# A change to a kernel

A Trainium2 kernel in raw Bass. Each change is traced through the code before it is run; then its result is given, and at the end why.

## The inputs

From the reference program:

~~~python
kernel_name = 'mk_gps_d2_gnn_r16_c71a63'
~~~

The reference program's inputs, by name, type and shape:

~~~text
x: float32 [625, 512]
src: int32 [20000]
dst: int32 [20000]
edge_weight: float32 [20000]
L0_gnn_weight: float32 [512, 512]
L0_mix_Wq: float32 [512, 512]
L0_mix_bq: float32 [512]
L0_mix_Wk: float32 [512, 512]
L0_mix_bk: float32 [512]
L0_mix_Wv: float32 [512, 512]
L0_mix_bv: float32 [512]
L0_mix_Wp: float32 [512, 512]
L0_mix_bp: float32 [512]
L0_ffn_ln1_g: float32 [512]
L0_ffn_ln1_b: float32 [512]
L0_ffn_Wq: float32 [512, 512]
L0_ffn_bq: float32 [512]
L0_ffn_Wk: float32 [512, 512]
L0_ffn_bk: float32 [512]
L0_ffn_Wv: float32 [512, 512]
L0_ffn_bv: float32 [512]
L0_ffn_Wo: float32 [512, 512]
L0_ffn_bo: float32 [512]
L0_ffn_gate_W: float32 [512, 8]
L0_ffn_gate_b: float32 [8]
L0_ffn_W1: float32 [8, 512, 2048]
L0_ffn_b1: float32 [8, 2048]
L0_ffn_W2: float32 [8, 2048, 512]
L0_ffn_b2: float32 [8, 512]
L1_gnn_Wq: float32 [2, 512, 512]
L1_gnn_bq: float32 [2, 512]
L1_gnn_Wk: float32 [2, 512, 512]
L1_gnn_Wv: float32 [2, 512, 512]
L1_gnn_Wo: float32 [2, 512, 512]
L1_gnn_bo: float32 [2, 512]
L1_gnn_W1: float32 [2, 128, 512]
L1_gnn_b1: float32 [2, 128]
L1_gnn_W2: float32 [2, 512, 128]
L1_gnn_b2: float32 [2, 512]
L1_gnn_g1: float32 [2, 512]
L1_gnn_beta1: float32 [2, 512]
L1_gnn_g2: float32 [2, 512]
L1_gnn_beta2: float32 [2, 512]
L1_gnn_ln_g: float32 [512]
L1_gnn_ln_b: float32 [512]
L1_mix_qkv_weight: float32 [1536, 512]
L1_mix_proj_weight: float32 [512, 512]
L1_mix_proj_bias: float32 [512]
L1_ffn_Wg: float32 [512, 8]
L1_ffn_W1: float32 [8, 512, 128]
L1_ffn_b1: float32 [8, 128]
L1_ffn_W2: float32 [8, 128, 512]
L1_ffn_b2: float32 [8, 512]
~~~

## The kernel

This version passes the check below. Parts that the changes do not touch are left out, as marked.

~~~python
from contextlib import ExitStack
import concourse.bass as bass
from concourse import mybir
F32 = mybir.dt.float32
BF16 = mybir.dt.bfloat16
FP16 = mybir.dt.float16
I32 = mybir.dt.int32
U32 = mybir.dt.uint32
ALU = mybir.AluOpType
ACT = mybir.ActivationFunctionType
AX = mybir.AxisListType.X
N = 625
D = 512
P = 128
KC = D // P
NC = 5
NP = N // NC
EDGES = 20000
ET = EDGES // NP
GT = 4
EG = ET // GT
EX = 8
FF = 2048
FC = FF // P
TT = 64
MAXT = (N + EX * (TT - 1)) // TT
KT = -(-N // TT)
F1 = 128
HD = 64
PAIRS = D // (2 * HD)
ASCALE = HD ** -0.5
HALF = [(0, 313), (313, 312)]
WIDE = [(0, 512), (512, 113)]
NO_EDGE = 1.0e30
EPS = 1e-5
COLS = {}
_n = 0
for _name, _w in [("mix_bq", 4), ("ffn_bq", 4), ("ffn_bk", 4)] + [
        (f"{v}{l}", w) for l in range(2) for v, w in
        [("bq", 4), ("bo", 4), ("b1", 1), ("b2", 4), ("g1", 4), ("beta1", 4), ("g2", 4), ("beta2", 4)]] + [
# ... lines 41 to 43 left out
NCOL = _n
ROWS = {n: i for i, n in enumerate(
    ["mix_bk", "mix_bv", "mix_bp", "ffn_bv", "ffn_bo", "ln1_g", "ln1_b", "ln_g", "ln_b", "proj_b"])}
RING = [("gnnW", "hp"), ("mixWq", "mq"), ("mixWk", "mk"), ("mixWv", "mv"), ("mixWp", "mp"), ("ffnWo", "ao"),
        ("gnnWo0", "wo0"), ("m1k", "nk"), ("gnnWo1", "wo1"), ("m1v", "nv"), ("m1q", "nq"), ("m1p", "np")]
STAGES = [
# ... lines 50 to 59 left out
UNIT = []
FIRST = {}
COUNT = {s: k for s, k, _ in STAGES}
# ... lines 63 to 65 left out
def freed_count(engine, unit):
    return sum(e == engine for e in UNIT[:unit + 1])
def build(nc, ins, out):
    ctx = ExitStack()
    with ctx:
        def sem(name):
            return ctx.enter_context(nc.semaphore(name))
        def sb(name, shape, dt=F32):
            return ctx.enter_context(nc.sbuf_tensor(name, shape, dt))
        xres = sb("xres", [NP, NC, D])
# ... lines 76 to 78 left out
        rows = sb("rows", [NP, len(ROWS), D])
        gate_b = sb("gate_b", [NP, EX])
        onesf = sb("onesf", [P, P])
        upper = sb("upper", [NP, NP])
        twos = sb("twos", [EX, NP])
        b2rows = sb("b2rows", [EX, D])
        gateW = sb("gateW", [P, KC, EX])
        gateW1 = sb("gateW1", [P, KC, EX])
        ffW1 = sb("ffW1", [P, KC, F1])
        ffW2 = sb("ffW2", [P, D])
        small = sb("small", [P, 640])
        idx = sb("idx", [NP, NC], U32)
        bounds = sb("bounds", [1, 2, EX], I32)
        tiles = sb("tiles", [1, 3, EX], I32)
        AR = 8192 + 30901
        arena = sb("arena", [P, AR])
        def at(off, p, *dims):
            n = 1
            for d in dims:
                n *= d
            v = arena[0:p, off:off + n]
            if len(dims) == 2:
                return v.rearrange("p (a b) -> p a b", b=dims[1])
            if len(dims) == 3:
                return v.rearrange("p (a b c) -> p a b c", b=dims[1], c=dims[2])
            return v
# ... lines 105 to 107 left out
        o_A = o_N + 3 * NC * D
        o_M = o_A + 8500
        ring = [at(o_ring + i * KC * D, P, KC, D) for i in range(2)]
        T1, T2, T3 = [at(o_T + i * KC * N, P, KC, N) for i in range(3)]
        N1, N2, N3 = [at(o_N + i * NC * D, NP, NC, D) for i in range(3)]
# ... lines 113 to 115 left out
        WT = at(o_T + KC * N, NP, NC, N)
        oa = [o_A]
        def take(p, *dims, dt=F32):
            n = 1
            for d in dims:
                n *= d
            w = n if dt in (F32, I32) else (n + 1) // 2
            v = arena[0:p, oa[0]:oa[0] + w]
            oa[0] += w
            assert oa[0] <= o_M
            if dt != F32:
                v = v.bitcast(dt)[:, 0:n]
            if len(dims) == 2:
                return v.rearrange("p (a b) -> p a b", b=dims[1])
            if len(dims) == 3:
                return v.rearrange("p (a b c) -> p a b c", b=dims[1], c=dims[2])
            return v
# ... lines 133 to 151 left out
        PT = take(NP, 2 * NC, 2 * NP)
        oa[0] = o_A
        fm = take(P, 4, D)
        bd = take(P, KC, 132)
        mz = take(NP, 2, 8)
        hid = at(o_A, P, N)
        EW1 = [at(0, P, KC, FF), at(o_ring + 8192, P, KC, FF)]
        EW2 = [at(o_ring, P, FC, D), at(o_ring + 16384, P, FC, D)]
        o_E = o_ring + 3 * 8192
        xs = at(o_E, TT, D)
        xsT = at(o_E + 1024, P, KC, TT)
        hT = at(o_E + 1280, P, FC, TT)
        hs = at(o_E + 2304, P, FF // 2)
# ... lines 165 to 172 left out
        PB = take(P, 2, N)
        hb = take(P, 4, 320)
        h1T = at(o_T + KC * N, P, EX, N)
        psum = ctx.enter_context(nc.psum_tensor("psum", [P, 8 * 512], F32))
        def bank(b, p, w, off=0):
            return psum[0:p, 512 * b + off:512 * b + off + w]
        xs_dram = nc.dram_tensor("token_rows", [(MAXT + 2) * TT, D], F32, kind="Internal").ap()
        ys_dram = nc.dram_tensor("expert_rows", [MAXT * TT, D], F32, kind="Internal").ap()
        unit_full, freed_a, freed_v = sem("unit_full"), sem("freed_a"), sem("freed_v")
        ld_edges, ld_x, ld_const = sem("ld_edges"), sem("ld_x"), sem("ld_const")
        ld_ring = [sem(f"ld_ring{i}") for i in range(2)]
        ld_ff = sem("ld_ff")
        consts = sem("consts")
        dve, actc = sem("dve"), sem("actc")
        ln_var, ln_sd, ln_out = sem("ln_var"), sem("ln_sd"), sem("ln_out")
# ... lines 188 to 197 left out
        A = []
# ... lines 199 to 202 left out
        gates_ready, slots_ready, scattered, zero_rows = (
            sem("gates_ready"), sem("slots_ready"), sem("scattered"), sem("zero_rows"))
        gathered = [sem(f"gathered{c}") for c in range(NC)]
        M = {n: sem(f"moe_{n}") for n in (
# ... lines 207 to 213 left out
        def full(eng, stage, i):
            eng.wait_ge(unit_full, FIRST[stage] + i % COUNT[stage] + 1)
        def stage_out(eng, stage, upto=None):
            last = FIRST[stage] + (COUNT[stage] if upto is None else upto) - 1
            for e, s in (("a", freed_a), ("v", freed_v)):
                if e in UNIT[FIRST[stage]:last + 1]:
                    eng.wait_ge(s, freed_count(e, last))
        def unit_bank(stage, i):
            return (FIRST[stage] + i) % 8
        def out_sem(stage, i):
            return freed_a if UNIT[FIRST[stage] + i] == "a" else freed_v
# ... lines 225 to 229 left out
        def _(sp):
            sp.dma_start(srci, ins["src"]).then_inc(ld_edges, 16)
            sp.dma_start(dsti, ins["dst"]).then_inc(ld_edges, 16)
            sp.dma_start(wgt, ins["edge_w"]).then_inc(ld_edges, 16)
            sp.dma_start(xres[:], ins["x"]).then_inc(ld_x, 16)
            sp.dma_start(ring[0], ins["gnnW"]).then_inc(ld_ring[0], 16)
            sp.dma_start(ring[1], ins["mixWq"]).then_inc(ld_ring[1], 16)
            sp.dma_start(cols[:], ins["cols"]).then_inc(ld_const, 16)
            sp.dma_start(rows[:], ins["rows"].partition_broadcast(NP)).then_inc(ld_const, 16)
            sp.dma_start(gate_b[:], ins["gate_b"].partition_broadcast(NP)).then_inc(ld_const, 16)
            sp.dma_start(b2rows[:], ins["l1_b2"]).then_inc(ld_const, 16)
            sp.dma_start(gateW[:], ins["gateW"]).then_inc(ld_const, 16)
            sp.dma_start(gateW1[:], ins["gateW1"]).then_inc(ld_const, 16)
            sp.dma_start(EW1[0], ins["moeW1"][0]).then_inc(M["first0"], 16)
            def ring_load(n):
                full(sp, RING[n - 2][1], -1)
                sp.dma_start(ring[n % 2], ins[RING[n][0]]).then_inc(ld_ring[n % 2], 16)
            def attention_loads(a, name, between=lambda: None):
                s = A[a]
                def load(i):
                    sp.dma_start(aw[:, 0:2], ins[name][i][:, 0:2]).then_inc(s["wqk"], 16)
                    sp.dma_start(aw[:, 2:3], ins[name][i][:, 2:3]).then_inc(s["wv"], 16)
                load(0)
                between()
                with sp.Fori(0, PAIRS - 1) as i:
                    sp.wait_ge(s["k"], i + 1)
                    sp.wait_ge(s["v"], i + 1)
                    load(i + 1)
# ... lines 258 to 263 left out
            def first_weights(buf, expert):
                sp.dma_start(EW1[buf], ins["moeW1"][expert]).then_inc(M[f"first{buf}"], 16)
            def second_weights(buf, expert):
                sp.dma_start(EW2[buf], ins["moeW2"][expert]).then_inc(M[f"second{buf}"], 16)
                for q in range(2):
                    sp.dma_start(eb2[buf][q * TT:(q + 1) * TT, :],
                                 ins["moe_b2"][expert, q * (D // 2):(q + 1) * (D // 2)].partition_broadcast(TT)
                                 ).then_inc(M[f"second{buf}"], 16)
# ... lines 272 to 287 left out
            def ff_loads(l):
                sp.dma_start(ffW1[:], ins[f"ffW1_{l}"]).then_inc(ld_ff, 16)
                sp.dma_start(ffW2[:], ins[f"ffW2_{l}"]).then_inc(ld_ff, 16)
            def later_loads():
                for n in range(6, 8):
                    ring_load(n)
                ff_loads(0)
                sp.dma_start(l1W1, ins["l1W1"]).then_inc(l1w, 16)
                sp.dma_start(l1W2, ins["l1W2"]).then_inc(l1w, 16)
            attention_loads(1, "att1", later_loads)
            ring_load(8)
# ... lines 299 to 306 left out
            sp.wait_ge(x_done, NC)
            sp.dma_start(out, xres[:]).then_inc(stored, 16)
            sp.wait_ge(stored, 16)
        @block.gpsimd
        def _(pool):
            pool.iota(iota_src[:, 0:N], [[1, N]], base=0, channel_multiplier=0,
                      allow_small_or_imprecise_dtypes=True).then_inc(consts, 1)
            pool.iota(iota_dst[:, 0:NP], [[1, NP]], base=0, channel_multiplier=0,
                      allow_small_or_imprecise_dtypes=True).then_inc(consts, 1)
            pool.iota(iota_g[:, 0, :], [[1, EG]], base=1, channel_multiplier=0,
                      allow_small_or_imprecise_dtypes=True).then_inc(consts, 1)
            pool.iota(iota_g[:, 1, :], [[-1, EG]], base=EG, channel_multiplier=0,
                      allow_small_or_imprecise_dtypes=True).then_inc(consts, 1)
            pool.memset(onesf[:], 1.0).then_inc(consts, 1)
            pool.memset(zero_bf, 0.0).then_inc(consts, 1)
            pool.memset(twos[:], 2.0).then_inc(consts, 1)
            pool.memset(ident[:], 0.0).then_inc(consts, 1)
            pool.memset(zero_rows_sb, 0.0).then_inc(consts, 1)
            pool.wait_ge(consts, 9)
            pool.affine_select(out=ident[:], in_=ident[:], compare_op=ALU.not_equal, fill=1.0, base=0,
                               pattern=[[-1, P]], channel_multiplier=1).then_inc(consts, 1)
            pool.affine_select(out=upper[:], in_=onesf[0:NP, 0:NP], compare_op=ALU.is_gt, fill=0.0, base=0,
                               pattern=[[1, NP]], channel_multiplier=-1).then_inc(consts, 1)
            for t in range(MAXT + 2):
                pool.dma_start(xs_dram[t * TT:(t + 1) * TT, :], zero_rows_sb).then_inc(
# ... lines 332 to 366 left out
        def _(pe):
            def take_bank(stage, i):
                n = FIRST[stage] + i
                if n >= 8:
                    e = UNIT[n - 8]
                    pe.wait_ge(freed_a if e == "a" else freed_v, freed_count(e, n - 8))
                return n % 8
            def rows_to_cols(stage, src, ready):
                for c in range(NC):
                    ready(c)
                    b = take_bank(stage, c)
                    for k in range(KC):
                        mm = pe.transpose(bank(b, P, NP, NP * k), src[:, c, k * P:(k + 1) * P], ident[0:NP, 0:NP])
                    mm.then_inc(unit_full, 1)
            def ring_ready(n):
                pe.wait_ge(ld_ring[n % 2], 16 * (n // 2 + 1))
            def product_rows(stage, srcT, n):
                ring_ready(n)
                for c in range(NC):
                    b = take_bank(stage, c)
                    for k in range(KC):
                        mm = pe.matmul(bank(b, NP, D), srcT[:, k, c * NP:(c + 1) * NP], ring[n % 2][:, k, :],
                                       start=(k == 0), stop=(k == KC - 1))
                    mm.then_inc(unit_full, 1)
            def product_cols(stage, srcT, n):
                ring_ready(n)
                for m in range(KC):
                    for h, (o, w) in enumerate(HALF):
                        b = take_bank(stage, 2 * m + h)
                        for k in range(KC):
                            mm = pe.matmul(bank(b, P, w), ring[n % 2][:, k, m * P:(m + 1) * P],
                                           srcT[:, k, o:o + w], start=(k == 0), stop=(k == KC - 1))
                        mm.then_inc(unit_full, 1)
            pe.wait_ge(consts, 11)
            pe.wait_ge(chunk_ind, 1)
            for h in range(2):
                pe.matmul(bank(h, 1, 400), onesf[0:NP, 0:1],
                          ind2.rearrange("p c t -> p (c t)")[:, 400 * h:400 * h + 400],
                          start=True, stop=True).then_inc(range_full, 1)
            pe.wait_ge(range_ready, 1)
            for c in range(NC):
# ... lines 408 to 435 left out
            for s in range(NC):
                for h in range(2):
                    b = take_bank("WT", 2 * s + h)
                    for c in (range(4) if h == 0 else [4]):
                        mm = pe.transpose(bank(b, NP, NP, NP * (c % 4)), Wrows[:, c, s * NP:(s + 1) * NP],
                                          ident[0:NP, 0:NP])
                    mm.then_inc(unit_full, 1)
            stage_out(pe, "WT")
            for c in range(NC):
                b = take_bank("agg", c)
                for s in range(NC):
                    mm = pe.matmul(bank(b, NP, D), WT[:, s, c * NP:(c + 1) * NP], N2[:, s, :],
                                   start=(s == 0), stop=(s == NC - 1))
                mm.then_inc(unit_full, 1)
            product_cols("mq", T1, 1)
            product_rows("mk", T1, 2)
            product_rows("mv", T1, 3)
            def key_values(stage, kr, vr):
                for m in range(KC):
                    b = take_bank(stage, m)
                    for c in range(NC):
                        pe.matmul(bank(b, P, P), kr[:, c, m * P:(m + 1) * P], vr[:, c, m * P:(m + 1) * P],
                                  start=(c == 0), stop=(c == NC - 1))
                    for c in range(NC):
                        mm = pe.matmul(bank(b, P, 1, P), kr[:, c, m * P:(m + 1) * P], onesf[0:NP, 0:1],
                                       start=(c == 0), stop=(c == NC - 1))
                    mm.then_inc(unit_full, 1)
            def query_products(stage, qT, w):
                for c in range(NC):
                    for h in range(2):
                        b = take_bank(stage, 2 * c + h)
                        for m in (2 * h, 2 * h + 1):
                            mm = pe.matmul(bank(b, NP, w, w * (m % 2)), qT[:, m, c * NP:(c + 1) * NP],
                                           bd[:, m, 0:w], start=True, stop=True)
                        mm.then_inc(unit_full, 1)
            stage_out(pe, "mk")
            stage_out(pe, "mv")
# ... lines 473 to 480 left out
            stage_out(pe, "yT")
            def attention(a, srcT):
                s = A[a]
                pe.nop().then_inc(s["ctx"], 1)
                def projection(w, i):
                    for h, (o, n) in enumerate(WIDE):
                        for k in range(KC):
                            mm = pe.matmul(bank(2 * w + h, P, n), aw[:, w, k, :], srcT[:, k, o:o + n],
                                           start=(k == 0), stop=(k == KC - 1))
                    mm.then_inc(s["qk"[w]], 1)
                def scores(i, t):
                    c, hh = divmod(t, 2)
                    if t < 2:
                        pe.wait_ge(s["qc"], i + 1)
                        pe.wait_ge(s["kc"], i + 1)
                    else:
                        pe.wait_ge(s["exp"], i * 10 + t - 1)
                    for h, (o, n) in enumerate(WIDE):
                        mm = pe.matmul(bank(2 * (t % 2) + h, NP, n), qt[hh * HD:(hh + 1) * HD, c * NP:(c + 1) * NP],
                                       kt[hh * HD:(hh + 1) * HD, o:o + n], start=True, stop=True)
                    mm.then_inc(s["score"], 1)
                def values(i):
                    pe.wait_ge(s["wv"], i * 16 + 16)
                    for c in range(NC):
                        for k in range(KC):
                            mm = pe.matmul(bank(4, NP, P, P * c), srcT[:, k, c * NP:(c + 1) * NP], aw[:, 2, k, :],
                                           start=(k == 0), stop=(k == KC - 1))
                    mm.then_inc(s["v"], 1)
                def turned(i, t):
                    c, hh = divmod(t, 2)
                    pe.wait_ge(s["prob"], i * 10 + t + 1)
                    if t == 0:
                        pe.wait_ge(s["vc"], i + 1)
                    for j in range(NC):
                        b, o = (4 + hh, NP * j) if j < 4 else (6, NP * hh)
                        mm = pe.matmul(bank(b, NP, NP, o), Pr[:, t % 2, j * NP:(j + 1) * NP], diag[:, t % 2, :],
                                       start=True, stop=True)
                    mm.then_inc(s["pT"], 1)
                def context(i, c):
                    pe.wait_ge(s["pTc"], i * 15 + 3 * c + 3)
                    pe.wait_ge(s["ctx"], i * 5 + c + 1)
                    for j in range(NC):
                        for hh in range(2):
                            mm = pe.matmul(psum[hh * HD:(hh + 1) * HD, 7 * 512:7 * 512 + NP],
                                           vv[:, j, hh * HD:(hh + 1) * HD],
                                           PT[:, c % 2 * NC + j, hh * NP:(hh + 1) * NP],
                                           start=(j == 0), stop=(j == NC - 1))
                    mm.then_inc(s["av"], 1)
# ... lines 529 to 557 left out
            rows_to_cols("tT", N3, lambda c: pe.wait_ge(ln_out, 2 * NC + c + 1))
            stage_out(pe, "tT")
            def gates(stage, srcT, W):
                b = take_bank(stage, 0)
                for c in range(NC):
                    for k in range(KC):
                        mm = pe.matmul(bank(b, NP, EX, EX * c), srcT[:, k, c * NP:(c + 1) * NP], W[:, k, :],
                                       start=(k == 0), stop=(k == KC - 1))
                mm.then_inc(unit_full, 1)
            pe.wait_ge(ld_const, 16 * 6)
            gates("gate0", T3, gateW)
            pe.wait_ge(gates_ready, 1)
            b = take_bank("rank", 0)
            onehot = small[0:NP, 200:240].rearrange("p (c e) -> p c e", e=EX)
            for c in range(NC + 1):
                for s in range(min(c + 1, NC)):
                    mm = pe.matmul(bank(b, NP, EX, EX * c), upper[:] if s == c else onesf[0:NP, 0:NP],
                                   onehot[:, s, :], start=(s == 0), stop=(s == min(c, NC - 1)))
            mm.then_inc(unit_full, 1)
            pe.wait_ge(slots_ready, 1)
            pe.nop().then_inc(M["y"], 1)
            def tile_columns(n):
                pe.wait_ge(M["xs"], n * 16 + 16)
                pe.matmul(bank(5, P, TT), xs[:, 0:P], ident[0:TT, 0:TT], start=True, stop=True)
                for k4 in range(1, KC):
                    mm = pe.transpose(bank(5, P, TT, TT * k4), xs[:, k4 * P:(k4 + 1) * P], ident[0:TT, 0:TT])
                mm.then_inc(M["xsT"], 1)
            tile_columns(0)
            with pe.Fori(0, EX // 2) as i:
                for par in range(2):
                    k = pe.value_load(tiles[0:1, 0, bass.ds(i * 2 + par, 1)], min_val=1, max_val=KT)
                    b0 = pe.value_load(tiles[0:1, 1, bass.ds(i * 2 + par, 1)], min_val=0, max_val=MAXT - 1)
                    with pe.Fori(0, k) as j:
# ... lines 591 to 619 left out
                        mm.then_inc(M["y"], 1)
            rows_to_cols("xnT1", N2, lambda c: pe.wait_ge(ln_out, 3 * NC + c + 1))
            stage_out(pe, "xnT1")
            for l in range(2):
# ... lines 624 to 628 left out
                for h, (o, w) in enumerate(HALF):
                    b = take_bank(f"ffa{l}", h)
                    for k in range(KC):
                        mm = pe.matmul(bank(b, P, w), ffW1[:, k, :], T2[:, k, o:o + w], start=(k == 0), stop=(k == KC - 1))
                    mm.then_inc(unit_full, 1)
                stage_out(pe, f"ffa{l}")
                for m in range(KC):
                    for h, (o, w) in enumerate(HALF):
                        b = take_bank(f"ffb{l}", 2 * m + h)
                        mm = pe.matmul(bank(b, P, w), ffW2[:, m * P:(m + 1) * P], hid[:, o:o + w], start=True, stop=True)
                        mm.then_inc(unit_full, 1)
                if l:
                    product_cols("nq", T1, 10)
                pe.wait_ge(bn_out, 8 * l + 8)
            for c in range(NC):
                b = take_bank("gN", c)
                for k in range(KC):
                    mm = pe.transpose(bank(b, NP, P, P * k), T2[:, k, c * NP:(c + 1) * NP], ident[:, :])
                mm.then_inc(unit_full, 1)
            stage_out(pe, "nk")
            stage_out(pe, "nv")
# ... lines 650 to 660 left out
            def hidden(stage, first):
                for n in range(COUNT[stage]):
                    f, h = divmod(first + n, 2)
                    o, w = HALF[h]
                    b = take_bank(stage, n)
                    for k in range(KC):
                        mm = pe.matmul(bank(b, P, w), l1W1[:, k, f * P:(f + 1) * P], T1[:, k, o:o + w],
                                       start=(k == 0), stop=(k == KC - 1))
                    mm.then_inc(unit_full, 1)
            hidden("h1a", 0)
            pe.wait_ge(pb_l, 2)
# ... lines 672 to 686 left out
        def _(act):
            def chunk_view(b):
                return bank(b, P, KC * NP).rearrange("p (k n) -> p k n", k=KC)
            def cols_out(stage, dst):
                for c in range(NC):
                    full(act, stage, c)
                    act.activation(dst[:, :, c * NP:(c + 1) * NP], chunk_view(unit_bank(stage, c)),
                                   ACT.Copy).then_inc(freed_a, 1)
            def rows_out(stage, dst, func=ACT.Copy):
                for c in range(NC):
                    full(act, stage, c)
                    act.activation(dst[:, c, :], bank(unit_bank(stage, c), NP, D), func).then_inc(freed_a, 1)
            def deviation(n):
                act.wait_ge(ln_var, n + 1)
                act.activation(small[0:NP, 40:45], small[0:NP, 30:35], ACT.Sqrt).then_inc(ln_sd, 1)
# ... lines 702 to 734 left out
            def attention(a, bk, dst):
                s = A[a]
                def queries(i):
                    act.wait_ge(s["q"], i + 1)
                    act.activation(qt, psum[:, 0:N], ACT.Identity, bias=nbq[:, bass.ds(i + a * KC, 1)],
                                   scale=-ASCALE).then_inc(s["qc"], 1)
                def keys(i):
                    act.wait_ge(s["k"], i + 1)
                    if bk:
                        act.activation(kt, psum[:, 1024:1024 + N], ACT.Identity,
                                       bias=cols[:, bass.ds(i + COLS[bk][0], 1)]).then_inc(s["kc"], 1)
                    else:
                        act.activation(kt, psum[:, 1024:1024 + N], ACT.Copy).then_inc(s["kc"], 1)
                def exponentials(i, t):
                    act.wait_ge(s["max"], i * 10 + t + 1)
                    if t >= 2:
                        act.wait_ge(s["pT"], i * 10 + t - 1)
                    sc = psum[0:NP, 1024 * (t % 2):1024 * (t % 2) + N]
                    nmax = small[0:NP, 80 + t:81 + t]
                    act.activation(Pr[:, t % 2, :], sc, ACT.Exp, bias=nmax, scale=-1.0,
                                   accum_out=None if a else small[0:NP, 120 + t:121 + t]).then_inc(s["exp"], 1)
                def turned_out(i, t):
                    c, hh = divmod(t, 2)
                    act.wait_ge(s["pT"], i * 10 + t + 1)
                    act.activation(PT[:, c % 2 * NC:c % 2 * NC + 4, hh * NP:(hh + 1) * NP],
                                   bank(4 + hh, NP, 4 * NP).rearrange("p (j n) -> p j n", j=4),
                                   ACT.Copy).then_inc(s["pTc"], 1)
                    if hh:
                        act.activation(PT[:, c % 2 * NC + 4, :], bank(6, NP, 2 * NP), ACT.Copy).then_inc(s["pTc"], 1)
                def context_out(i, c):
                    act.wait_ge(s["av"], i * 5 + c + 1)
                    act.activation(dst[:, bass.ds(i, 1), c * NP:(c + 1) * NP], bank(7, P, NP).unsqueeze(1),
                                   ACT.Copy).then_inc(s["ctx"], 1)
# ... lines 768 to 786 left out
                pair(PAIRS - 1, True)
            act.wait_ge(ld_const, 16 * 6)
            act.wait_ge(nbq_ready, 3)
            attention(0, "ffn_bk", T2)
# ... lines 791 to 795 left out
            def tile_columns(n):
                act.wait_ge(M["xsT"], n + 1)
                act.activation(xsT.rearrange("p a b -> p (a b)"), bank(5, P, KC * TT), ACT.Copy).then_inc(M["xsTa"], 1)
# ... lines 799 to 817 left out
            def batch_deviation(n):
                act.wait_ge(bn_var, n + 1)
                act.activation(small[:, 40:44], small[:, 30:34], ACT.Sqrt).then_inc(bn_sd, 1)
# ... lines 821 to 830 left out
                                   bias=col(f"b1{l}")).then_inc(freed_a, 1)
                batch_deviation(2 * l + 1)
            for m in range(KC):
                for h, (o, w) in enumerate(HALF):
                    full(act, "nq", 2 * m + h)
                    act.activation(T3[:, m, o:o + w], bank(unit_bank("nq", 2 * m + h), P, w), ACT.Relu).then_inc(freed_a, 1)
            rows_out("gN", N2)
            deviation(4)
            cols_out("noT", T2)
            deviation(5)
            cols_out("zT", T1)
            act.wait_ge(gl_in, 2)
            act.activation(small[0:NP, 240:280], small[0:NP, 160:200], ACT.Exp).then_inc(gl_out, 1)
            for w in range(2):
                for h, (o, n) in enumerate([(0, 4 * NP), (4 * NP, NP)]):
                    full(act, "pb", 2 * w + h)
                    act.activation(PB[:, w, o:o + n], bank(unit_bank("pb", 2 * w + h), P, n), ACT.Copy).then_inc(freed_a, 1)
            for n in range(16):
                f, h = divmod(n, 2)
# ... lines 850 to 854 left out
        def _(ve):
            done = [0]
            def link(ins_):
                done[0] += 1
                ins_.then_inc(dve, 1)
                ve.wait_ge(dve, done[0])
            def layer_norm(n, src, dst, gamma=None, beta=None):
                for c in range(NC):
                    ve.bn_stats(small[0:NP, 6 * c:6 * c + 6], src[:, c, :]) if c < NC - 1 else link(
                        ve.bn_stats(small[0:NP, 6 * c:6 * c + 6], src[:, c, :]))
                for c in range(NC):
                    i_ = ve.bn_aggr(small[0:NP, 50 + 2 * c:52 + 2 * c], small[0:NP, 6 * c:6 * c + 6])
                link(i_)
                mv = small[0:NP, 50:60].rearrange("p (c t) -> p c t", t=2)
                ve.tensor_scalar(small[0:NP, 30:35], mv[:, :, 1], EPS, None, ALU.add).then_inc(ln_var, 1)
                ve.wait_ge(ln_sd, n + 1)
                link(ve.reciprocal(small[0:NP, 60:65], small[0:NP, 40:45]))
                for c in range(NC):
                    i_ = ve.tensor_scalar(dst[:, c, :], src[:, c, :], mv[:, c, 0:1], small[0:NP, 60 + c:61 + c],
                                          ALU.subtract, ALU.mult)
                    if gamma is None:
                        i_.then_inc(ln_out, 1)
                    else:
                        link(i_)
                        link(ve.tensor_tensor(dst[:, c, :], dst[:, c, :], row(gamma), ALU.mult))
                        ve.tensor_tensor(dst[:, c, :], dst[:, c, :], row(beta), ALU.add).then_inc(ln_out, 1)
# ... lines 881 to 890 left out
            link(ve.tensor_copy(wbf, wrest[:, 0]))
            link(ve.tensor_copy(wpart[:, 1], wbf))
            link(ve.tensor_tensor(wpart[:, 2], wrest[:, 0], wpart[:, 1], ALU.subtract))
            ve.wait_ge(ld_x, 16)
            layer_norm(0, xres, N1)
            ve.wait_ge(range_full, 2)
            ve.wait_ge(consts, 11)
            flat = g_cnt.rearrange("p c g -> p (c g)")
            for h in range(2):
                w = NC * EG // 2
                link(ve.tensor_reduce(flat[:, w * h:w * h + w],
                                      bank(h, 1, 400).rearrange("p (g t) -> p g t", t=GT), AX, ALU.add))
            link(ve.tensor_scalar(g_cnt, g_cnt, 0.5, None, ALU.is_gt))
# ... lines 904 to 929 left out
            for s in range(NC):
                full(ve, "WT", 2 * s + 1)
                ve.tensor_copy(WT[:, s, 4 * NP:N], bank(unit_bank("WT", 2 * s + 1), NP, NP)).then_inc(freed_v, 1)
            for c in range(NC):
                full(ve, "agg", c)
                i_ = ve.scalar_tensor_tensor(xres[:, c, :], bank(unit_bank("agg", c), NP, D), 0.0, xres[:, c, :],
                                             ALU.max, ALU.add)
                i_.then_inc(freed_v, 1)
            ve.wait_ge(ld_const, 16 * 6)
            for n in range(8):
                m, h = divmod(n, 2)
                o, w = HALF[h]
                full(ve, "mq", n)
                b = unit_bank("mq", n)
                ve.tensor_scalar(fm[:, 0, 0:w], bank(b, P, w), col("mix_bq", m), 0.0, ALU.add, ALU.min).then_inc(fm_min, 1)
                link(ve.tensor_scalar(fm[:, 2, 0:w], bank(b, P, w), col("mix_bq", m), 1.0, ALU.add, ALU.add))
                ve.wait_ge(fm_exp, n + 1)
# ... lines 947 to 949 left out
            for c in range(NC):
                full(ve, "mk", c)
                link(ve.tensor_tensor(fm[0:NP, 2, :], bank(unit_bank("mk", c), NP, D), row("mix_bk"), ALU.add))
                ve.tensor_scalar(fm[0:NP, 0, :], fm[0:NP, 2, :], 0.0, None, ALU.min).then_inc(fm_min, 1)
                ve.wait_ge(fm_exp, 8 + c + 1)
                ve.scalar_tensor_tensor(N1[:, c, :], fm[0:NP, 2, :], 1.0, fm[0:NP, 1, :], ALU.add,
                                        ALU.max).then_inc(freed_v, 1)
                ve.wait_ge(freed_v, freed_count("v", FIRST["mk"] + c))
            for c in range(NC):
                full(ve, "mv", c)
                ve.tensor_tensor(N3[:, c, :], bank(unit_bank("mv", c), NP, D), row("mix_bv"), ALU.add).then_inc(freed_v, 1)
            def diagonal_blocks(stage, hd, turn):
                ve.wait_ge(bd_zero, turn)
                for m in range(KC):
                    full(ve, stage, m)
                    b = unit_bank(stage, m)
                    for h in range(P // hd):
                        r = slice(h * hd, (h + 1) * hd)
                        ve.tensor_copy(bd[r, m, r], psum[r, 512 * b + h * hd:512 * b + (h + 1) * hd])
                        i_ = ve.tensor_copy(bd[r, m, P + h:P + h + 1], psum[r, 512 * b + P:512 * b + P + 1])
                    i_.then_inc(freed_v, 1)
            def divided(stage, hd, dst, eps=None):
                nh = P // hd
                for c in range(NC):
                    for h in range(2):
                        full(ve, stage, 2 * c + h)
                        v = bank(unit_bank(stage, 2 * c + h), NP, 2 * (P + nh)).rearrange("p (m w) -> p m w", m=2)
                        z = mz[:, :, 0:nh]
                        if eps is None:
                            link(ve.reciprocal(z, v[:, :, P:P + nh]))
                        else:
                            link(ve.tensor_scalar(z, v[:, :, P:P + nh], eps, None, ALU.add))
                            link(ve.reciprocal(z, z))
                        for m in range(2):
                            o = (2 * h + m) * P
                            i_ = ve.tensor_tensor(
                                dst[:, c, o:o + P].rearrange("p (h d) -> p h d", d=hd),
                                v[:, m, 0:P].rearrange("p (h d) -> p h d", d=hd),
                                z[:, m, :].unsqueeze(2).to_broadcast([NP, nh, hd]), ALU.mult)
                            if m == 0:
                                link(i_)
                        i_.then_inc(freed_v, 1)
                        ve.wait_ge(freed_v, freed_count("v", FIRST[stage] + 2 * c + h))
            def add_rows(stage, base, dst, bias):
                for c in range(NC):
                    full(ve, stage, c)
                    link(ve.tensor_tensor(dst[:, c, :], bank(unit_bank(stage, c), NP, D), base[:, c, :], ALU.add))
                    ve.tensor_tensor(dst[:, c, :], dst[:, c, :], row(bias), ALU.add).then_inc(freed_v, 1)
                ve.wait_ge(freed_v, freed_count("v", FIRST[stage] + NC - 1))
# ... lines 999 to 1005 left out
            def attention(a, bv):
                s = A[a]
                def values(i):
                    ve.wait_ge(s["v"], i + 1)
                    for c, w in ((0, 4), (4, 1)):
                        src_ = bank(4 + c // 4, NP, P * w).rearrange("p (c d) -> p c d", d=P)
                        if bv:
                            b_ = rows[:, ROWS[bv], bass.ds(i * P, P)].unsqueeze(1).to_broadcast([NP, w, P])
                            i_ = ve.tensor_tensor(vv[:, c:c + w, :], src_, b_, ALU.add)
                        else:
                            i_ = ve.tensor_copy(vv[:, c:c + w, :], src_)
                    i_.then_inc(s["vc"], 1)
                def largest(i, t):
                    ve.wait_ge(s["score"], i * 10 + t + 1)
                    sc = psum[0:NP, 1024 * (t % 2):1024 * (t % 2) + N]
                    if a:
                        ve.memset(small[0:1, 90 + t:91 + t], 0.0)
                        ve.tensor_tensor_reduce(sc, sc, maskb[:, t // 2, :], 1.0, 3.0e38, ALU.add, ALU.min,
                                                small[0:NP, 80 + t:81 + t]).then_inc(s["max"], 1)
                    else:
                        ve.tensor_reduce(small[0:NP, 80 + t:81 + t], sc, AX, ALU.min).then_inc(s["max"], 1)
                def sums(i, t):
                    total = small[0:NP, 120 + t:121 + t]
# ... lines 1029 to 1048 left out
                            values(i)
            attention(0, "ffn_bv")
            add_rows("ao", N1, N2, "ffn_bo")
            layer_norm(2, N2, N3, "ln1_g", "ln1_b")
            lg = small[0:NP, 160:200].rearrange("p (c e) -> p c e", e=EX)
            ex = small[0:NP, 240:280].rearrange("p (c e) -> p c e", e=EX)
            one = small[0:NP, 200:240].rearrange("p (c e) -> p c e", e=EX)
            tmp = small[0:NP, 280:320].rearrange("p (c e) -> p c e", e=EX)
            mx = small[0:NP, 320:325]
            sm = small[0:NP, 325:330]
            gw = small[0:NP, 330:335]
            v5 = small[0:NP, 335:340]
            bc = lambda x: x.unsqueeze(2).to_broadcast([NP, NC, EX])
            def exp_gates(stage, n, bias):
                full(ve, stage, 0)
                v = bank(unit_bank(stage, 0), NP, NC * EX).rearrange("p (c e) -> p c e", e=EX)
                if bias:
                    i_ = ve.tensor_tensor(lg, v, gate_b[:].unsqueeze(1).to_broadcast([NP, NC, EX]), ALU.add)
                else:
                    i_ = ve.tensor_copy(lg, v)
                i_.then_inc(freed_v, 1)
                ve.wait_ge(freed_v, freed_count("v", FIRST[stage]))
                link(ve.tensor_reduce(mx, lg, AX, ALU.max))
                ve.tensor_tensor(lg, lg, bc(mx), ALU.subtract).then_inc(gl_in, 1)
                ve.wait_ge(gl_out, n)
                link(ve.tensor_reduce(sm, ex, AX, ALU.add))
            exp_gates("gate0", 1, True)
            link(ve.reciprocal(gw, sm))
            e8 = small[0:NP, 340:348]
            for e in range(EX):
                i_ = ve.memset(e8[:, e:e + 1], float(EX - e))
            link(i_)
            link(ve.tensor_reduce(v5, ex, AX, ALU.max))
            link(ve.tensor_tensor(tmp, ex, bc(v5), ALU.is_equal))
            link(ve.tensor_tensor(tmp, tmp, e8.unsqueeze(1).to_broadcast([NP, NC, EX]), ALU.mult))
            link(ve.tensor_reduce(v5, tmp, AX, ALU.max))
            ve.tensor_tensor(one, e8.unsqueeze(1).to_broadcast([NP, NC, EX]), bc(v5), ALU.is_equal).then_inc(gates_ready, 1)
            steps = small[0:NP, 500:500 + KT]
            over = small[0:NP, 512:512 + EX * KT].rearrange("p (e k) -> p e k", k=KT)
# ... lines 1088 to 1139 left out
            def batch_norm(n, g, beta):
                for m in range(KC):
                    for h, (o, w) in enumerate(HALF):
                        i_ = ve.bn_stats(small[:, 400 + 12 * m + 6 * h:406 + 12 * m + 6 * h], T2[:, m, o:o + w])
                link(i_)
                for m in range(KC):
                    i_ = ve.bn_aggr(small[:, 460 + 2 * m:462 + 2 * m], small[:, 400 + 12 * m:412 + 12 * m])
                link(i_)
                mv = small[:, 460:468].rearrange("p (m t) -> p m t", t=2)
                ve.tensor_scalar(small[:, 30:34], mv[:, :, 1], EPS, None, ALU.add).then_inc(bn_var, 1)
                ve.wait_ge(bn_sd, n + 1)
                link(ve.reciprocal(small[:, 470:474], small[:, 40:44]))
                link(ve.tensor_tensor(small[:, 474:478], small[:, 470:474], cols[:, COLS[g][0]:COLS[g][0] + 4], ALU.mult))
                link(ve.tensor_tensor(small[:, 478:482], small[:, 474:478], mv[:, :, 0], ALU.mult))
                link(ve.tensor_tensor(small[:, 482:486], cols[:, COLS[beta][0]:COLS[beta][0] + 4], small[:, 478:482],
                                      ALU.subtract))
                for m in range(KC):
                    i_ = ve.tensor_scalar(T2[:, m, :], T2[:, m, :], small[:, 474 + m:475 + m], small[:, 482 + m:483 + m],
                                          ALU.mult, ALU.add)
                    i_.then_inc(bn_out, 1)
                ve.wait_ge(bn_out, 4 * (n + 1))
            def add_cols(stage, base, bias):
                for n in range(8):
                    m, h = divmod(n, 2)
                    o, w = HALF[h]
                    full(ve, stage, n)
                    ve.scalar_tensor_tensor(T2[:, m, o:o + w], bank(unit_bank(stage, n), P, w), col(bias, m),
                                            base[:, m, o:o + w], ALU.add, ALU.add).then_inc(freed_v, 1)
                ve.wait_ge(freed_v, freed_count("v", FIRST[stage] + 7))
            for l in range(2):
                attention(1 + l, None)
                add_cols(f"wo{l}", T1 if l == 0 else T2, f"bo{l}")
                batch_norm(2 * l, f"g1{l}", f"beta1{l}")
                add_cols(f"ffb{l}", T2, f"b2{l}")
                batch_norm(2 * l + 1, f"g2{l}", f"beta2{l}")
            stage_out(ve, "gN")
            layer_norm(4, N2, N2, "ln_g", "ln_b")
            ve.wait_ge(ln_out, 5 * NC)
            for c in range(NC):
                i_ = ve.tensor_tensor(xres[:, c, :], xres[:, c, :], N2[:, c, :], ALU.add)
            link(i_)
            diagonal_blocks("nkv", 32, 2)
            divided("no", 32, N2, 1e-15)
            add_rows("np", xres, xres, "proj_b")
            layer_norm(5, xres, N1)
            exp_gates("gate1", 2, False)
            for c in range(NC):
                i_ = ve.max(small[0:NP, 500 + 8 * c:508 + 8 * c], ex[:, c, :])
            link(i_)
# ... lines 1189 to 1209 left out
            for c in range(NC):
                full(ve, "o1", c)
                ve.tensor_tensor(xres[:, c, :], bank(unit_bank("o1", c), NP, D), xres[:, c, :], ALU.add).then_inc(x_done, 1)
def kernel(**inputs):
    import numpy as np
# ... lines 1215 to 1217 left out
    def as_rows(x):
        return x.reshape(NC, NP, D).transpose(1, 0, 2)
    def edges(x):
        return x.reshape(ET, NP).T
    def weight(w):
        return w.reshape(w.shape[0] // P, P, w.shape[1]).transpose(1, 0, 2)
    def pair_weights(q, k, v):
        w = np.stack([q, k, v]).reshape(3, KC, P, PAIRS, P)
        return w.transpose(3, 2, 0, 1, 4)
# ... lines 1227 to 1232 left out
    arrays = {
        "src": edges(a["src"]), "dst": edges(a["dst"]), "edge_w": edges(a["edge_weight"]), "x": as_rows(a["x"]),
        "cols": np.concatenate([vectors[n].reshape(w, P) for n, (_, w) in COLS.items()]).T,
        "rows": np.stack([a[n] for n in (
            "L0_mix_bk", "L0_mix_bv", "L0_mix_bp", "L0_ffn_bv", "L0_ffn_bo", "L0_ffn_ln1_g", "L0_ffn_ln1_b",
            "L1_gnn_ln_g", "L1_gnn_ln_b", "L1_mix_proj_bias")]),
        "gate_b": a["L0_ffn_gate_b"], "moe_b2": a["L0_ffn_b2"], "l1_b2": a["L1_ffn_b2"],
        "gateW": weight(a["L0_ffn_gate_W"]), "gateW1": weight(a["L1_ffn_Wg"]),
        "gnnW": weight(a["L0_gnn_weight"]), "mixWq": weight(a["L0_mix_Wq"]), "mixWk": weight(a["L0_mix_Wk"]),
        "mixWv": weight(a["L0_mix_Wv"]), "mixWp": weight(a["L0_mix_Wp"]), "ffnWo": weight(a["L0_ffn_Wo"]),
        "att0": pair_weights(a["L0_ffn_Wq"], a["L0_ffn_Wk"], a["L0_ffn_Wv"]),
        "moeW1": a["L0_ffn_W1"].reshape(EX, KC, P, FF).transpose(0, 2, 1, 3),
        "moeW2": a["L0_ffn_W2"].reshape(EX, FC, P, D).transpose(0, 2, 1, 3),
        "m1q": weight(qkv[0:D].T), "m1k": weight(qkv[D:2 * D].T), "m1v": weight(qkv[2 * D:].T),
# ... lines 1247 to 1257 left out
    ins = {k[3:]: nc.dram_tensor(k, v.shape, mybir.dt.from_np(v.dtype), kind="ExternalInput").ap()
           for k, v in arrays.items()}
    out = nc.dram_tensor("out_rows", [NP, NC, D], F32, kind="ExternalOutput").ap()
# ... lines 1261 to 1264 left out
~~~

## The check

Each version is built for the chip and then run in the instruction-level simulator with its race detector on. The run must end, and the outputs must be finite and agree with the reference within bounds. A version can fail by a data race, a semaphore race, a deadlock, NaN or inf, wrong values, a read of memory that it has not written, or a refusal by the build. The simulator fills memory that was never written with NaN and refuses most reads of bytes that still belong to an earlier tile.

## Change 1, to the kernel above

~~~diff
--- before.py
+++ after.py
@@ -31,6 +31,7 @@
 ASCALE = HD ** -0.5
 HALF = [(0, 313), (313, 312)]
 WIDE = [(0, 512), (512, 113)]
+WMIN = 64
 NO_EDGE = 1.0e30
 EPS = 1e-5
 COLS = {}
@@ -82,11 +83,11 @@
         upper = sb("upper", [NP, NP])
         twos = sb("twos", [EX, NP])
         b2rows = sb("b2rows", [EX, D])
-        gateW = sb("gateW", [P, KC, EX])
-        gateW1 = sb("gateW1", [P, KC, EX])
+        gateW = sb("gateW", [P, KC * EX + WMIN])
+        gateW1 = sb("gateW1", [P, KC * EX + WMIN])
         ffW1 = sb("ffW1", [P, KC, F1])
         ffW2 = sb("ffW2", [P, D])
-        small = sb("small", [P, 640])
+        small = sb("small", [P, 688])
         idx = sb("idx", [NP, NC], U32)
         bounds = sb("bounds", [1, 2, EX], I32)
         tiles = sb("tiles", [1, 3, EX], I32)
@@ -155,6 +156,7 @@
         bd = take(P, KC, 132)
         mz = take(NP, 2, 8)
         hid = at(o_A, P, N)
+        GN = at(o_A + 3000, NP, NC, D)
         EW1 = [at(0, P, KC, FF), at(o_ring + 8192, P, KC, FF)]
         EW2 = [at(o_ring, P, FC, D), at(o_ring + 16384, P, FC, D)]
         o_E = o_ring + 3 * 8192
@@ -238,8 +240,8 @@
             sp.dma_start(rows[:], ins["rows"].partition_broadcast(NP)).then_inc(ld_const, 16)
             sp.dma_start(gate_b[:], ins["gate_b"].partition_broadcast(NP)).then_inc(ld_const, 16)
             sp.dma_start(b2rows[:], ins["l1_b2"]).then_inc(ld_const, 16)
-            sp.dma_start(gateW[:], ins["gateW"]).then_inc(ld_const, 16)
-            sp.dma_start(gateW1[:], ins["gateW1"]).then_inc(ld_const, 16)
+            sp.dma_start(gateW[:, 0:KC * EX], ins["gateW"]).then_inc(ld_const, 16)
+            sp.dma_start(gateW1[:, 0:KC * EX], ins["gateW1"]).then_inc(ld_const, 16)
             sp.dma_start(EW1[0], ins["moeW1"][0]).then_inc(M["first0"], 16)
             def ring_load(n):
                 full(sp, RING[n - 2][1], -1)
@@ -322,7 +324,9 @@
             pool.memset(twos[:], 2.0).then_inc(consts, 1)
             pool.memset(ident[:], 0.0).then_inc(consts, 1)
             pool.memset(zero_rows_sb, 0.0).then_inc(consts, 1)
-            pool.wait_ge(consts, 9)
+            pool.memset(gateW[:, KC * EX:], 0.0).then_inc(consts, 1)
+            pool.memset(gateW1[:, KC * EX:], 0.0).then_inc(consts, 1)
+            pool.wait_ge(consts, 11)
             pool.affine_select(out=ident[:], in_=ident[:], compare_op=ALU.not_equal, fill=1.0, base=0,
                                pattern=[[-1, P]], channel_multiplier=1).then_inc(consts, 1)
             pool.affine_select(out=upper[:], in_=onesf[0:NP, 0:NP], compare_op=ALU.is_gt, fill=0.0, base=0,
@@ -397,7 +401,7 @@
                             mm = pe.matmul(bank(b, P, w), ring[n % 2][:, k, m * P:(m + 1) * P],
                                            srcT[:, k, o:o + w], start=(k == 0), stop=(k == KC - 1))
                         mm.then_inc(unit_full, 1)
-            pe.wait_ge(consts, 11)
+            pe.wait_ge(consts, 13)
             pe.wait_ge(chunk_ind, 1)
             for h in range(2):
                 pe.matmul(bank(h, 1, 400), onesf[0:NP, 0:1],
@@ -457,7 +461,7 @@
                         pe.matmul(bank(b, P, P), kr[:, c, m * P:(m + 1) * P], vr[:, c, m * P:(m + 1) * P],
                                   start=(c == 0), stop=(c == NC - 1))
                     for c in range(NC):
-                        mm = pe.matmul(bank(b, P, 1, P), kr[:, c, m * P:(m + 1) * P], onesf[0:NP, 0:1],
+                        mm = pe.matmul(bank(b, P, WMIN, P), kr[:, c, m * P:(m + 1) * P], onesf[0:NP, 0:WMIN],
                                        start=(c == 0), stop=(c == NC - 1))
                     mm.then_inc(unit_full, 1)
             def query_products(stage, qT, w):
@@ -561,18 +565,18 @@
                 b = take_bank(stage, 0)
                 for c in range(NC):
                     for k in range(KC):
-                        mm = pe.matmul(bank(b, NP, EX, EX * c), srcT[:, k, c * NP:(c + 1) * NP], W[:, k, :],
-                                       start=(k == 0), stop=(k == KC - 1))
+                        mm = pe.matmul(bank(b, NP, WMIN, WMIN * c), srcT[:, k, c * NP:(c + 1) * NP],
+                                       W[:, k * EX:k * EX + WMIN], start=(k == 0), stop=(k == KC - 1))
                 mm.then_inc(unit_full, 1)
             pe.wait_ge(ld_const, 16 * 6)
             gates("gate0", T3, gateW)
             pe.wait_ge(gates_ready, 1)
             b = take_bank("rank", 0)
-            onehot = small[0:NP, 200:240].rearrange("p (c e) -> p c e", e=EX)
-            for c in range(NC + 1):
-                for s in range(min(c + 1, NC)):
-                    mm = pe.matmul(bank(b, NP, EX, EX * c), upper[:] if s == c else onesf[0:NP, 0:NP],
-                                   onehot[:, s, :], start=(s == 0), stop=(s == min(c, NC - 1)))
+            onehot = small[0:NP, 640:688]
+            pe.matmul(bank(b, NP, EX * (NC + 1)), upper[:], onehot, start=True, stop=False, skip_group_check=True)
+            for d in range(1, NC + 1):
+                mm = pe.matmul(bank(b, NP, EX * (NC + 1 - d), EX * d), onesf[0:NP, 0:NP],
+                               onehot[:, 0:EX * (NC + 1 - d)], start=False, stop=(d == NC), skip_group_check=True)
             mm.then_inc(unit_full, 1)
             pe.wait_ge(slots_ready, 1)
             pe.nop().then_inc(M["y"], 1)
@@ -834,9 +838,9 @@
                 for h, (o, w) in enumerate(HALF):
                     full(act, "nq", 2 * m + h)
                     act.activation(T3[:, m, o:o + w], bank(unit_bank("nq", 2 * m + h), P, w), ACT.Relu).then_inc(freed_a, 1)
-            rows_out("gN", N2)
+            rows_out("gN", GN)
+            cols_out("noT", T2)
             deviation(4)
-            cols_out("noT", T2)
             deviation(5)
             cols_out("zT", T1)
             act.wait_ge(gl_in, 2)
@@ -894,7 +898,7 @@
             ve.wait_ge(ld_x, 16)
             layer_norm(0, xres, N1)
             ve.wait_ge(range_full, 2)
-            ve.wait_ge(consts, 11)
+            ve.wait_ge(consts, 13)
             flat = g_cnt.rearrange("p c g -> p (c g)")
             for h in range(2):
                 w = NC * EG // 2
@@ -1052,7 +1056,7 @@
             layer_norm(2, N2, N3, "ln1_g", "ln1_b")
             lg = small[0:NP, 160:200].rearrange("p (c e) -> p c e", e=EX)
             ex = small[0:NP, 240:280].rearrange("p (c e) -> p c e", e=EX)
-            one = small[0:NP, 200:240].rearrange("p (c e) -> p c e", e=EX)
+            one = small[0:NP, 640:680].rearrange("p (c e) -> p c e", e=EX)
             tmp = small[0:NP, 280:320].rearrange("p (c e) -> p c e", e=EX)
             mx = small[0:NP, 320:325]
             sm = small[0:NP, 325:330]
@@ -1061,7 +1065,7 @@
             bc = lambda x: x.unsqueeze(2).to_broadcast([NP, NC, EX])
             def exp_gates(stage, n, bias):
                 full(ve, stage, 0)
-                v = bank(unit_bank(stage, 0), NP, NC * EX).rearrange("p (c e) -> p c e", e=EX)
+                v = bank(unit_bank(stage, 0), NP, NC * WMIN).rearrange("p (c e) -> p c e", e=WMIN)[:, :, 0:EX]
                 if bias:
                     i_ = ve.tensor_tensor(lg, v, gate_b[:].unsqueeze(1).to_broadcast([NP, NC, EX]), ALU.add)
                 else:
@@ -1077,6 +1081,7 @@
             e8 = small[0:NP, 340:348]
             for e in range(EX):
                 i_ = ve.memset(e8[:, e:e + 1], float(EX - e))
+            i_ = ve.memset(small[0:NP, 680:688], 0.0)
             link(i_)
             link(ve.tensor_reduce(v5, ex, AX, ALU.max))
             link(ve.tensor_tensor(tmp, ex, bc(v5), ALU.is_equal))
@@ -1172,14 +1177,14 @@
                 batch_norm(2 * l, f"g1{l}", f"beta1{l}")
                 add_cols(f"ffb{l}", T2, f"b2{l}")
                 batch_norm(2 * l + 1, f"g2{l}", f"beta2{l}")
-            stage_out(ve, "gN")
-            layer_norm(4, N2, N2, "ln_g", "ln_b")
-            ve.wait_ge(ln_out, 5 * NC)
-            for c in range(NC):
-                i_ = ve.tensor_tensor(xres[:, c, :], xres[:, c, :], N2[:, c, :], ALU.add)
-            link(i_)
             diagonal_blocks("nkv", 32, 2)
             divided("no", 32, N2, 1e-15)
+            stage_out(ve, "gN")
+            layer_norm(4, GN, GN, "ln_g", "ln_b")
+            ve.wait_ge(ln_out, 5 * NC)
+            for c in range(NC):
+                i_ = ve.tensor_tensor(xres[:, c, :], xres[:, c, :], GN[:, c, :], ALU.add)
+            link(i_)
             add_rows("np", xres, xres, "proj_b")
             layer_norm(5, xres, N1)
             exp_gates("gate1", 2, False)
@@ -1237,7 +1242,7 @@
             "L0_mix_bk", "L0_mix_bv", "L0_mix_bp", "L0_ffn_bv", "L0_ffn_bo", "L0_ffn_ln1_g", "L0_ffn_ln1_b",
             "L1_gnn_ln_g", "L1_gnn_ln_b", "L1_mix_proj_bias")]),
         "gate_b": a["L0_ffn_gate_b"], "moe_b2": a["L0_ffn_b2"], "l1_b2": a["L1_ffn_b2"],
-        "gateW": weight(a["L0_ffn_gate_W"]), "gateW1": weight(a["L1_ffn_Wg"]),
+        "gateW": weight(a["L0_ffn_gate_W"]).reshape(P, -1), "gateW1": weight(a["L1_ffn_Wg"]).reshape(P, -1),
         "gnnW": weight(a["L0_gnn_weight"]), "mixWq": weight(a["L0_mix_Wq"]), "mixWk": weight(a["L0_mix_Wk"]),
         "mixWv": weight(a["L0_mix_Wv"]), "mixWp": weight(a["L0_mix_Wp"]), "ffnWo": weight(a["L0_ffn_Wo"]),
         "att0": pair_weights(a["L0_ffn_Wq"], a["L0_ffn_Wk"], a["L0_ffn_Wv"]),
~~~

### Trace

1. The diff, hunk by hunk:
 - `WMIN = 64` is a new constant.
 - `gateW` and `gateW1` become flat [128, 96], and `small` grows to 688 columns.
 - `GN` is a new arena view at `o_A + 3000`.
 - The two gate DMAs write columns 0:32.
 - Two Pool memsets are added, and the `consts` thresholds go 9→11 (Pool) and 11→13 (PE and Vector).
 - The `key_values` ones product widens from 1 to 64 columns.
 - `gates` writes 64 columns per chunk.
 - The rank product becomes six matmuls with `skip_group_check`.
 - Scalar writes gN into `GN`, and `deviation(4)` moves behind `cols_out("noT", T2)`.
 - `one` moves to `small` 640:680, with a memset of 680:688.
 - `exp_gates` reads with stride 64.
 - On Vector, `nkv` and `no` now precede norm 4.
 - The host reshapes the gate weights.

2. Space. The growth is 2·64·4 + 48·4 = 704 bytes per partition. The printed tensors sum to: arena 156372, xres 10240, rows 20480, ffW1 and ffW2 4096, b2rows 2048, small 2752, gates 768, and about 1700 for the rest. That is near 198.5 kB against about 208 KiB usable on the SBUF page. Lines 76 to 78 hide a few tensors, so no exact total can be formed. The growth is small.

3. `consts`. Pool increments four times by iota, then for onesf, zero_bf, twos, ident and zero_rows (9), then for the two gate tails (11). Pool waits for 11, and two affine_selects bring it to 13. PE and Vector wait for 13, so `ident` and `upper` are still covered. Further waits on `consts`, if any, lie in left-out lines. All the increments printed come from Pool.

4. Gate weights. Is every byte of `W[:, k * EX:k * EX + WMIN]` written? k=0 reads 0:64, k=1 reads 8:72, and k=3 reads 24:88, inside 96. DMA writes 0:32 and the memset writes 32:96, which are disjoint. PE waits `ld_const` 96 (six DMAs of 16, all six printed) and `consts` 13 before `gates("gate0", T3, gateW)`. The host array is (P, KC, EX) reshaped to (P, 32), so column k·8+e is right, and the shape matches `gateW[:, 0:KC * EX]`.

5. Gate output. Chunk c lands at 64c. For c=4 that is 256:320, inside one 512-float bank. Its first 8 columns are the logits, and the other 56 mix in finite neighbours. Each chunk's `start` clears the bank's bits but not its data, per the PSUM page, and earlier chunks have finished accumulating by then. `exp_gates` takes 320 columns viewed as 5×64, sliced 0:8, which matches. The call for gate1 is left out; it goes through the same helper and its Vector reader is the same function.

6. `key_values`. The widened output occupies columns 128:192 of the bank, and rhs `onesf[0:NP, 0:64]` is fully written. The 128-column product before it is complete when the second group starts. `diagonal_blocks` reads 0:128 and column 128 only. Nothing else sits in 129:192.

7. Rank. The first matmul writes columns 0:48 as upperᵀ·onehot with start. For d=1 the output is 8:48 from rhs 0:40; for d=3 it is 24:48 from 0:24; for d=5 it is 40:48 from 0:8. Block c=0 gets upper·h0. Block c=2 gets upper·h2 + ones·h1 + ones·h0. Block 5 gets upper·0 plus ones·(h4..h0). These equal the old sums. Only the first matmul clears bits; it sets them on all 48 columns, so the later writes add. The partial last `stop` does nothing on the chip, and the flag passed asks for its group check to be skipped.

8. Is the zero block 680:688 written before PE reads it? The memset follows the eight e8 memsets, and `link(i_)` now attaches to it and waits. Vector is FIFO, so the e8 values ahead of it are covered just as the first seven were before. The write to `one` comes later and increments `gates_ready`, for which PE waits. Nothing reaches the rank product unwritten. Columns 640:688 are new, so nothing printed shares them. Left-out slot code uses `one` by name where it uses that handle.

9. `GN` placement. It spans o_A+3000 to o_A+5560, below o_M = o_A+8500. The printed views laid from `o_A` whose offsets can be counted are fm (0:2048), bd (2048:2576), mz (to 2592) and hid (0:625). None touches it. Attention buffers such as `PT` may share these columns. Scalar writes only after `full(act, "gN", c)`, and PE reached gN after the attention, wo1, ffb1 and `bn_out` chain, so all those uses are finished.

10. `PB` and `hb` come from `take`, possibly continuing at 2592 and so overlapping GN. Could they be written while GN is live? `PB` is filled from pb units, which follow the gate1 softmax. On Vector, gate1 comes after layer_norm 5, itself after `link(i_)` of the xres addition that last reads GN. `hb` belongs to the final hidden phase, which works on T1 from zT, also after norm 5. Both are safely later. The homes of `l1W1` and `l1W2` are on left-out lines. They load during attention 1 and must outlive attention 2's buffers at o_A, so o_A would not hold them; 4096 + 4096 floats fit the first 8192 exactly.

11. Reordering, tested for a cycle. Vector: nkv, then no into N2, then waits for gN's release, then norm 4, which waits `ln_sd` 5. Scalar: gN out, noT out, then `deviation(4)`. noT needs PE transposes of N2. Those need only `divided`, which Vector issues before norm 4. PE's noT banks need units eight earlier, inside `no`, freed by the same code. np may fill banks before Vector is ready, and the np drain comes after norm 4 without Scalar needing np first. No cycle appears. The readiness condition of noT is in left-out lines 650 to 660; a sensible one counts `no` releases, and `ln_out` 25 there would be the one dangerous form.

12. Counts. freed_v order stays nkv, no, np. freed_a order stays nq, gN, noT, zT. `ln_out` still reaches 25 before norm 5, and `ln_var` and `ln_sd` keep their order 5, 6.

13. Data hazards of the move. `divided` now writes N2 without gN ever being there; N2's earlier reader xnT1 is far behind through PE and Vector waits. Scalar writes T2 for noT after PE's unit_full, which follows PE's gN reads of T2 and Vector's batch norm. `layer_norm(4, GN, GN)` reads after `stage_out(ve, "gN")`. Its statistics in `small` 0:65 do not meet mz. The xres addition happens before `add_rows("np", xres, ...)`, so the value is the same sum.

14. Weighing. No certain fault was found. The riskiest new access is Scalar's write of GN over old attention storage, closed by `full(act, stage, c)` behind the bn_out chain. Next is the noT-before-deviation order, closed by `divided` running first on Vector. Residual risk lies in left-out lines. The forecast is a pass.

Verdict before the run: it passes the check (chance of passing: 88 in 100).

### Result

The version passed the check.

## Why change 1 passed

A near version failed with a data race:

~~~text
RaceCondition: Single-core race (core 0)
WRITE(token_rows) without proper synchronization with prior op WRITE(token_rows) that updates scattered to 16, but this WRITE only waited on scattered >= 0. Both are SDMA packets (numbered per (queue, engine) ring, over the whole run, in the order their producers registered them): prior is packet #36 on SWDGE queue 0 (qPoolDynamic) engine 0; current is packet #37 on SWDGE queue 0 (qPoolDynamic) engine 5: different SDMA engines of one queue, and nothing but a waited semaphore orders packets across engines. Remedy: wait the earlier DMA's semaphore before issuing the later one, or keep every pack [cut]
[cut]
~~~

From that version to this one:

~~~diff
--- before.py
+++ after.py
@@ -88,5 +88,5 @@
         ffW1 = sb("ffW1", [P, KC, F1])
         ffW2 = sb("ffW2", [P, D])
-        small = sb("small", [P, 640])
+        small = sb("small", [P, 688])
         idx = sb("idx", [NP, NC], U32)
         bounds = sb("bounds", [1, 2, EX], I32)
@@ -573,11 +573,10 @@
             pe.wait_ge(gates_ready, 1)
             b = take_bank("rank", 0)
-            onehot = small[0:NP, 200:240]
+            onehot = small[0:NP, 640:688]
+            pe.matmul(bank(b, NP, EX * (NC + 1)), upper[:], onehot, start=True, stop=False, skip_group_check=True)
             for d in range(1, NC + 1):
-                pe.matmul(bank(b, NP, EX * (NC + 1 - d), EX * d), onesf[0:NP, 0:NP], onehot[:, 0:EX * (NC + 1 - d)],
-                          start=(d == 1), stop=(d == NC), skip_group_check=True)
-            pe.matmul(bank(b, NP, EX), upper[:], onehot[:, 0:EX], start=True, stop=True, skip_group_check=True)
-            pe.matmul(bank(b, NP, EX * (NC - 1), EX), upper[:], onehot[:, EX:], start=False, stop=True,
-                      skip_group_check=True).then_inc(unit_full, 1)
+                mm = pe.matmul(bank(b, NP, EX * (NC + 1 - d), EX * d), onesf[0:NP, 0:NP],
+                               onehot[:, 0:EX * (NC + 1 - d)], start=False, stop=(d == NC), skip_group_check=True)
+            mm.then_inc(unit_full, 1)
             pe.wait_ge(slots_ready, 1)
             pe.nop().then_inc(M["y"], 1)
@@ -1058,5 +1057,5 @@
             lg = small[0:NP, 160:200].rearrange("p (c e) -> p c e", e=EX)
             ex = small[0:NP, 240:280].rearrange("p (c e) -> p c e", e=EX)
-            one = small[0:NP, 200:240].rearrange("p (c e) -> p c e", e=EX)
+            one = small[0:NP, 640:680].rearrange("p (c e) -> p c e", e=EX)
             tmp = small[0:NP, 280:320].rearrange("p (c e) -> p c e", e=EX)
             mx = small[0:NP, 320:325]
@@ -1083,4 +1082,5 @@
             for e in range(EX):
                 i_ = ve.memset(e8[:, e:e + 1], float(EX - e))
+            i_ = ve.memset(small[0:NP, 680:688], 0.0)
             link(i_)
             link(ve.tensor_reduce(v5, ex, AX, ALU.max))
~~~

The easiest place to break is the rank bank, where several matmuls accumulate over different column ranges. The version holds because the only `start=True` comes first and spans all 48 columns: `pe.matmul(bank(b, NP, EX * (NC + 1)), upper[:], onehot, start=True, stop=False, skip_group_check=True)`. The five ones-products then add with `start=False`.

The near version formed the prefix sums over 8:48 first, then issued `pe.matmul(bank(b, NP, EX), upper[:], onehot[:, 0:EX], start=True, ...)`. By the Trainium skill's PSUM page, a starting matmul clears the written-bits of the whole 2 KiB bank in the quadrants it writes, and leaves the data. The following `start=False` product over 8:40 therefore overwrote the prefixes. Chunks 1 to 4 kept only their rank within the chunk, while the totals at 40:48 survived.

Tokens of one expert in different chunks could then get equal slots. The message shows two unordered writes of `token_rows` on `scattered`, likely two such row scatters that hit one row. The slot code is left out, so that pair is inferred. The deciding rule comes from the skill page; the message shows its consequence. The moved `GN` and the 48-column `onehot` are legal beside this, the last block zeroed by `ve.memset(small[0:NP, 680:688], 0.0)` before `gates_ready`. Chip behaviour was not run.

The trace in hindsight. The forecast was right. Step 7 decided it: "Only the first matmul clears bits; it sets them on all 48 columns, so the later writes add". Its block sums recount correctly, and step 8 closes the new zero columns. Step 10 guesses at the homes and sizes of `l1W1` and `l1W2`, step 11 at the wait before noT, and step 8 leans on unprinted slot code. The pass settles, for the simulator's run on these inputs, that no deadlock, reported race or refused unwritten read follows from those lines. Step 14 ranks `GN` as riskiest, whereas the near version failed at the rank product.

To carry over. When accumulation groups over different column ranges of one PSUM bank, in the same quadrants, are merged or reordered, list every `start=True` in issue order and check that none comes between a partial sum and a later matmul that must add to it. A wrong rank may surface as a race between scattered rows rather than as wrong values.
